# A change to a kernel

A Trainium2 kernel in raw Bass. Each change is traced through the code before it is run; then its result is given, and at the end why.

## The reference

~~~python
import numpy as np
import jax
import jax.numpy as jnp
def _softmax(x, axis=-1):
    return jax.nn.softmax(x, axis=axis)
def _gelu(x):
    return jax.nn.gelu(x, approximate=True)
def _silu(x):
    return jax.nn.silu(x)
def _sigmoid(x):
    return jax.nn.sigmoid(x)
def _layernorm(x, axis=-1, eps=1e-5):
    m = jnp.mean(x, axis=axis, keepdims=True)
    v = jnp.var(x, axis=axis, keepdims=True)
    return (x - m) / jnp.sqrt(v + eps)
def _scatter_add(tgt, idx, src, axis=0):
    return tgt.at[idx].add(src)
def _segment_sum(src, seg, n):
    return jax.ops.segment_sum(src, seg, n)
kernel_name = 'mk_conv_preact_d1_conv_nhwc1024_a5e183'
def setup_inputs(seed: int = 0):
    np.random.seed(seed)
    _w = jnp.asarray
    def _rec_inputs():
        import jax
        import jax.numpy as jnp
        _gk = jax.random.key(seed)
        x = -0.0002928 + 1 * jax.random.normal(jax.random.fold_in(_gk, 1), (2, 16, 128, 1024), jnp.float32)
        return x
    x = _rec_inputs()
    def _L0_conv_setup():
        import jax, jax.numpy as jnp
        import numpy as np
        EMBED_DIM = 1024
        NUM_HEADS = 16
        LB_HEADS = 8
        LA_HEADS = 8
        HEAD_DIM = EMBED_DIM // NUM_HEADS
        def _masked_attention(xf, Wq, Wk, Wv, lookahead):
            q = jnp.einsum('bnd,hed->bhne', xf, Wq)
            k = jnp.einsum('bnd,hed->bhne', xf, Wk)
            v = jnp.einsum('bnd,hed->bhne', xf, Wv)
            scale = 1.0 / jnp.sqrt(jnp.asarray(q.shape[-1], q.dtype))
            s = jnp.einsum('bhqe,bhke->bhqk', q, k) * scale
            n = s.shape[-1]
            i = jnp.arange(n)
            mask = i[:, None] <= i[None, :] if lookahead else i[:, None] >= i[None, :]
            s = jnp.where(mask, s, jnp.finfo(s.dtype).min)
            p = jax.nn.softmax(s, axis=-1)
            return jnp.einsum('bhqk,bhke->bhqe', p, v)
        key = jax.random.key(seed)
        ks = jax.random.split(key, 8)
        B, T, F, D = (2, 16, 128, EMBED_DIM)
        def xavier(k, shape):
            fan_out, fan_in = (shape[-2], shape[-1])
            lim = float(np.sqrt(6.0 / (fan_in + fan_out)))
            return jax.random.uniform(k, shape, jnp.float32, -lim, lim)
        return {'x': jax.random.normal(ks[0], (B, T, F, D), jnp.float32), 'Wq_lb': xavier(ks[1], (LB_HEADS, HEAD_DIM, D)), 'Wk_lb': xavier(ks[2], (LB_HEADS, HEAD_DIM, D)), 'Wv_lb': xavier(ks[3], (LB_HEADS, HEAD_DIM, D)), 'Wq_la': xavier(ks[4], (LA_HEADS, HEAD_DIM, D)), 'Wk_la': xavier(ks[5], (LA_HEADS, HEAD_DIM, D)), 'Wv_la': xavier(ks[6], (LA_HEADS, HEAD_DIM, D)), 'Wo': xavier(ks[7], (D, D))}
    _L0_conv_all = _L0_conv_setup()
    _L0_conv_in = {k: v for k, v in _L0_conv_all.items() if k in ('Wq_lb', 'Wk_lb', 'Wv_lb', 'Wq_la', 'Wk_la', 'Wv_la', 'Wo', )}
    del _L0_conv_all
    return {
        "x": x,
        "L0_conv_Wq_lb": _L0_conv_in["Wq_lb"],
        "L0_conv_Wk_lb": _L0_conv_in["Wk_lb"],
        "L0_conv_Wv_lb": _L0_conv_in["Wv_lb"],
        "L0_conv_Wq_la": _L0_conv_in["Wq_la"],
        "L0_conv_Wk_la": _L0_conv_in["Wk_la"],
        "L0_conv_Wv_la": _L0_conv_in["Wv_la"],
        "L0_conv_Wo": _L0_conv_in["Wo"],
    }
def reference(x, L0_conv_Wq_lb, L0_conv_Wk_lb, L0_conv_Wv_lb, L0_conv_Wq_la, L0_conv_Wk_la, L0_conv_Wv_la, L0_conv_Wo):
    import jax
    import jax.numpy as jnp
    def _L0_conv_ref(x, Wq_lb, Wk_lb, Wv_lb, Wq_la, Wk_la, Wv_la, Wo):
        import jax, jax.numpy as jnp
        import numpy as np
        EMBED_DIM = 1024
        NUM_HEADS = 16
        LB_HEADS = 8
        LA_HEADS = 8
        HEAD_DIM = EMBED_DIM // NUM_HEADS
        def _masked_attention(xf, Wq, Wk, Wv, lookahead):
            q = jnp.einsum('bnd,hed->bhne', xf, Wq)
            k = jnp.einsum('bnd,hed->bhne', xf, Wk)
            v = jnp.einsum('bnd,hed->bhne', xf, Wv)
            scale = 1.0 / jnp.sqrt(jnp.asarray(q.shape[-1], q.dtype))
            s = jnp.einsum('bhqe,bhke->bhqk', q, k) * scale
            n = s.shape[-1]
            i = jnp.arange(n)
            mask = i[:, None] <= i[None, :] if lookahead else i[:, None] >= i[None, :]
            s = jnp.where(mask, s, jnp.finfo(s.dtype).min)
            p = jax.nn.softmax(s, axis=-1)
            return jnp.einsum('bhqk,bhke->bhqe', p, v)
        B, T, F, D = x.shape
        xf = x.reshape(B, T * F, D)
        o_lb = _masked_attention(xf, Wq_lb, Wk_lb, Wv_lb, lookahead=False)
        o_la = _masked_attention(xf, Wq_la, Wk_la, Wv_la, lookahead=True)
        o = jnp.concatenate([o_lb, o_la], axis=1)
        o = o.reshape(B, T * F, D)
        out = jnp.einsum('bnd,od->bno', o, Wo)
        return out.reshape(B, T, F, D)
    def _gn(v, G=32, eps=1e-5):
        B_, H_, W_, C_ = v.shape
        g = v.reshape(B_, H_, W_, G, C_ // G)
        m = jnp.mean(g, axis=(1, 2, 4), keepdims=True)
        s = jnp.var(g, axis=(1, 2, 4), keepdims=True)
        return ((g - m) / jnp.sqrt(s + eps)).reshape(v.shape)
    def _ln_c(v, eps=1e-6):
        m = jnp.mean(v, axis=-1, keepdims=True)
        s = jnp.var(v, axis=-1, keepdims=True)
        return (v - m) / jnp.sqrt(s + eps)
    def _ln_t(v, eps=1e-5):
        m = jnp.mean(v, axis=-1, keepdims=True)
        s = jnp.var(v, axis=-1, keepdims=True)
        return (v - m) / jnp.sqrt(s + eps)
    def _to_tokens(v):
        B_, H_, W_, C_ = v.shape
        return v.reshape(B_, H_ * W_, C_)
    def _from_tokens(t, like):
        return t.reshape(like.shape)
    x = x + _L0_conv_ref(_gn(x), L0_conv_Wq_lb, L0_conv_Wk_lb, L0_conv_Wv_lb, L0_conv_Wq_la, L0_conv_Wk_la, L0_conv_Wv_la, L0_conv_Wo)
    return x
_drawn_inputs = setup_inputs
def setup_inputs(seed=0):
    import zlib
    import numpy as np
    out = dict(_drawn_inputs(seed))
    spreads = {}
    factors = {}
    for name, (base, spread) in spreads.items():
        noise = np.random.default_rng([zlib.crc32(name.encode()), seed]).standard_normal(out[name].shape)
        drawn = base * np.exp(spread * noise) if base else spread * noise
        out[name] = jnp.asarray(drawn.astype(out[name].dtype))
    for name, factor in factors.items():
        out[name] = (out[name] * factor).astype(out[name].dtype)
    return out
~~~

## The kernel

This version passes the check below. Parts that the changes do not touch are left out, as marked.

~~~python
from contextlib import ExitStack
import concourse.bass as bass
from concourse import mybir
F32 = mybir.dt.float32
F32R = mybir.dt.float32r
BF16 = mybir.dt.bfloat16
ALU = mybir.AluOpType
ACT = mybir.ActivationFunctionType
AX = mybir.AxisListType
P = 128
B = 2
T = 2048
D = 1024
E = 64
HEADS = 8
KINDS = 2
LB, LA = 0, 1
G_HEADS = KINDS * B * HEADS
NC = D // P
NQ = 512
GROUP = 32
GN_EPS = 1e-5
SCALE = float(E) ** -0.5
MASKED = -1.0e30
def reached(eng, sem, value):
    if isinstance(value, int) and value <= 0:
        return
    eng.wait_ge(sem, value)
BLOCKS = 16
PAIR_BLOCKS = 8
V_RAWS = 4
# ... lines 32 to 37 stand in the diff
            return ctx.enter_context(nc.sbuf_tensor(name, shape, dt))
        def sem(name):
# ... lines 40 to 46 stand in the diff
        vh = sb("vh", [P, NC, NQ], F32R)
        vl = sb("vl", [P, NC, NQ], F32R)
# ... lines 49 to 64 stand in the diff
        channel_ready = sem("channel_ready")
        mean_summed = sem("mean_summed")
        spread_ready = sem("spread_ready")
        var_summed = sem("var_summed")
        var_ready = sem("var_ready")
# ... lines 70 to 76 stand in the diff
        out_a = sem("out_a")
        out_d = sem("out_d")
        stored_a = [sem(f"stored_a{n}") for n in range(2)]
        stored_d = [sem(f"stored_d{n}") for n in range(2)]
        def blocks(eng, final, body):
            for u in range(2):
                body(u, u, True)
            turns = PAIR_BLOCKS // 2 - final
            with eng.Fori(1, turns) as m:
                for u in range(2):
# ... lines 87 to 97 stand in the diff
        def _(sp):
# ... lines 99 to 124 stand in the diff
                                  4 * u + q, n * 4 + tile(b, kind, q))
# ... lines 126 to 168 stand in the diff
                                        stop=(c == NC - 1 and w is wl))
                            last.then_inc(tile_done, 1)
# ... lines 171 to 180 left out
        def split_block(eng, high, u, r, freed):
            reached(eng, tile_done, freed)
            if high:
                eng.wait_ge(w_loaded, r * 16 + 16)
                eng.activation(wh[:, u, :, :], w_raw[:, :].rearrange("p (c e) -> p c e", c=NC),
                               ACT.Copy).then_inc(w_high, 1)
            else:
                eng.wait_ge(w_high, r + 1)
                eng.tensor_tensor(wl[:, u, :, :], w_raw[:, :].rearrange("p (c e) -> p c e", c=NC),
                                  wh[:, u, :, :].bitcast(F32), ALU.subtract).then_inc(w_low, 1)
# ... lines 191 to 197 stand in the diff
                    eng.wait_ge(w_loaded, 16 * (r + 1))
                    eng.activation(vh[:, cs, :], src, ACT.Copy).then_inc(w_high, 1)
                else:
                    eng.wait_ge(w_high, r + 1)
# ... lines 202 to 209 left out
        def weights_and_tiles(eng, high, b):
            stage, stored, done = (stage_a, stored_a, out_a) if high else (stage_d, stored_d, out_d)
            copy = eng.copy if high else eng.tensor_copy
            odd = 0 if high else 1
# ... lines 214 to 238 stand in the diff
            nc.vector.memset(average[:, :], 0.0).then_inc(average_ready, 1)
            dve.wait_ge(average_ready, 1)
# ... lines 241 to 281 stand in the diff
M_UNITS = 40
AHEAD = 3
# ... lines 284 to 297 stand in the diff
        t -= 4 * (s + 1)
        s += 1
    over = t - 4 * s
    qb, j = (s, t) if kind == LB else (STAGES - 1 - s, TOK - 1 - t)
    if over < 0:
        return s, t, qb, j, 0, NQ, None
    if kind == LB:
        return s, t, qb, j, over * P, NQ - over * P, over * P
    return s, t, qb, j, 0, NQ - over * P, NQ - (over + 1) * P
def max_unit(kind, n):
# ... lines 308 to 317 left out
    return (s, r, m, TOK - 1 - 4 * s - r, T - hi, hi - lo,
            None if diagonal is None else T - keys)
# ... lines 320 to 334 stand in the diff
            if at == t and has_next:
                plan.append(("split", True, u))
# ... lines 337 to 342 stand in the diff
    return ([("split", False, u) for u in range(RAW_UNITS)]
            + [("max", False, n) for n in range(4)] + [("shift", False, 0)]
# ... lines 345 to 347 left out
def attend(nc, x_res, wo, qk_s, v_s, out):
    with ExitStack() as ctx:
        def sb(name, shape, dt=F32):
            return ctx.enter_context(nc.sbuf_tensor(name, shape, dt))
        def sem(name):
            return ctx.enter_context(nc.semaphore(name))
# ... lines 354 to 359 left out
        raw = sb("raw", [P, 2, HALF])
        probs = sb("probs", [P, 4, NQ])
# ... lines 362 to 367 stand in the diff
        o_low = sb("o_low", [P, JP, RR], F32R)
        wo_h = sb("wo_h", [P, JP, D], F32R)
        wo_l = sb("wo_l", [P, JP, D], F32R)
        res = sb("res", [P, 2, NQ])
# ... lines 372 to 378 left out
        def bank(name):
            return ctx.enter_context(nc.psum_tensor(name, [P, NQ], F32))
        scores = [bank(f"scores{n}") for n in range(4)]
        max_bank = [bank(f"max{n}") for n in range(2)]
# ... lines 383 to 389 stand in the diff
        cleared = sem("cleared")
        eye_made = sem("eye_made")
# ... lines 392 to 400 left out
        exp_done = sem("exp_done")
        high_act = sem("high_act")
        high_dve = sem("high_dve")
        low_pool = sem("low_pool")
# ... lines 405 to 411 stand in the diff
        projected = sem("projected")
        added = sem("added")
        stored = sem("stored")
        def pairs(eng, body):
            body(0, LB, LB)
# ... lines 417 to 423 stand in the diff
            for step, _, n in prologue():
                do(step, LB, 0, 0, n)
            def pair(i, kind, then):
                for p in range(2):
                    of = kind if p == 0 else then
                    following = (i, 1) if p == 0 else (i + 1, 0)
                    has_before = p == 1 or not isinstance(i, int) or i > 0
                    for step, later, n in slots(of is not None, has_before):
                        if later:
                            do(step, of, *following, n)
# ... lines 434 to 453 stand in the diff
            def load_raw(i, p, kind):
                row = i + kind * PAIRS // 2
                for u in range(RAW_UNITS):
                    slot = (p * RAW_UNITS + u) % 2
# ... lines 458 to 470 left out
            def residual(g):
                reached(sp, stored, g * 16)
                sp.dma_start(res[:, :, :].rearrange("p a n -> p (a n)"),
                             x_res[bass.ds(g, 1)].rearrange("a p d -> (a p) d")).then_inc(res_loaded, 16)
            def rows_out(g):
# ... lines 476 to 491 stand in the diff
                        residual(before + 1)
            pairs(sp, pair)
            rows_out(G_HEADS - 1)
            sp.wait_ge(stored, 16 * G_HEADS)
        @block.gpsimd
        def _(pool):
# ... lines 498 to 507 left out
            def do(step, kind, i, p, n):
                if step == "split":
# ... lines 510 to 516 stand in the diff
                                                      q1[0:E, p, cols].bitcast(F32), ALU.subtract)
                    elif n < 4:
                        low = k1[E:P, p, cols]
                        ins = nc.gpsimd.tensor_tensor(low, raw[E:P, slot, :], low.bitcast(F32), ALU.subtract)
                    else:
                        ins = nc.gpsimd.tensor_tensor(
                            v[:, p, :, 2 * E:3 * E], raw[:, slot, :].rearrange("p (t e) -> p t e", e=E),
# ... lines 524 to 530 stand in the diff
                    nc.gpsimd.tensor_tensor(p_low[:, n % 4, 0:cols], probs[:, n % 4, 0:cols],
                                            p_high[:, n % 4, 0:cols].bitcast(F32),
                                            ALU.subtract).then_inc(low_pool, 1)
                elif step == "round":
                    pool.wait_ge(o_high_ready, count(i, p, 1, 0))
                    nc.gpsimd.tensor_tensor(o_low[:, :, :], o_full[:, :, :], o_high[:, :, :].bitcast(F32),
                                            ALU.subtract).then_inc(o_low_ready, 1)
# ... lines 538 to 547 stand in the diff
                    act.wait_ge(raw_loaded[slot], 32 * (i * RAW_UNITS + ((p * RAW_UNITS + n) // 2 + 1)))
# ... lines 549 to 559 left out
                elif step == "shift":
                    act.wait_ge(row_ready, count(i, p, STAGES, n + 1))
                    qb = n if kind == LB else STAGES - 1 - n
                    nc.scalar.activation(q2[E:E + 1, p, qb * NQ:(qb + 1) * NQ], side[E:E + 1, :],
                                         ACT.Copy).then_inc(shift_ready, 1)
                elif step == "scores":
                    cols = score_tile(kind, n)[5]
                    act.wait_ge(scored, count(i, p, S_TILES, n + 1))
# ... lines 568 to 574 stand in the diff
                elif step == "values":
                    s, at = score_tile(kind, n)[:2]
                    if at == 4 * (s + 1) - 1:
# ... lines 578 to 583 stand in the diff
                    nc.scalar.activation(o_high[:, :, :], o_full[:, :, :], ACT.Copy).then_inc(o_high_ready, 1)
            heads(act, do)
        @block.vector
        def _(dve):
            for p in range(2):
# ... lines 589 to 591 left out
                nc.vector.memset(v[:, p, :, 3 * E:VC].bitcast(F32), 0.0).then_inc(cleared, 1)
            dve.wait_ge(cleared, 8)
            for p in range(2):
                nc.vector.memset(k2[E:E + 1, p, :].bitcast(F32), 1.0).then_inc(cleared, 1)
# ... lines 596 to 605 stand in the diff
                    dve.wait_ge(max_scored, count(i, p, M_UNITS, n + 1))
                    nc.vector.tensor_reduce(part_max[:, s % 2, r, m:m + 1], max_bank[n % 2][:, 0:cols],
                                            AX.X, ALU.max).then_inc(max_read, 1)
                    if r == 3 and m == s:
                        dve.wait_ge(max_read, count(i, p, M_UNITS, n + 1))
                        nc.vector.tensor_reduce(minus_max[:, s % 2, :], part_max[:, s % 2, :, 0:s + 1],
# ... lines 612 to 643 stand in the diff
                    dve.wait_ge(res_loaded, 16 * count(i, p, 1, 0))
                    nc.vector.tensor_tensor(res[:, half, :], side[:, :], res[:, half, :],
                                            ALU.add).then_inc(added, 1)
            heads(dve, do)
        @block.tensor
        def _(pe):
            pe.wait_ge(consts, 4)
            pe.wait_ge(cleared, 10)
            def do(step, kind, i, p, n):
# ... lines 653 to 665 left out
                elif step == "shift":
# ... lines 667 to 670 left out
                    for r in range(4):
                        at = r if kind == LB else 3 - r
                        last = nc.tensor.matmul(side[:, at * P:(at + 1) * P],
                                                minus_max[:, n % 2, r:r + 1].broadcast_to([P, P]),
                                                eye_r[:, :], start=True, stop=True)
                    last.then_inc(row_ready, 1)
                elif step == "scores":
# ... lines 678 to 685 stand in the diff
                    queries = slice(qb * NQ + col, qb * NQ + col + cols)
# ... lines 687 to 730 left out
def kernel(**inputs):
# ... lines 732 to 739 left out
    weights = {w: f32(inputs[f"L0_conv_{w}"]) for w in
               ("Wq_lb", "Wk_lb", "Wv_lb", "Wq_la", "Wk_la", "Wv_la", "Wo")}
# ... lines 742 to 752 left out
    qk_s = nc.dram_tensor("qk_s", (G_HEADS, P, T), F32, kind="Internal").ap()
    v_s = nc.dram_tensor("v_s", (G_HEADS, P, TOK, E), F32, kind="Internal").ap()
# ... lines 755 to 757 left out
    rows = result.results[0]["out"].reshape(KINDS, B, HEADS, P, D).transpose(1, 0, 2, 3, 4)
    return rows.reshape(x.shape)
~~~

## The check

Each version is built for the chip and then run in the instruction-level simulator with its race detector on. The run must end, and the outputs must be finite and agree with the reference within bounds. A version can fail by a data race, a semaphore race, a deadlock, NaN or inf, wrong values, a read of memory that it has not written, or a refusal by the build. The simulator fills memory that was never written with NaN and refuses most reads of bytes that still belong to an earlier tile.

## Change 1, to the kernel above

~~~diff
--- before.py
+++ after.py
@@ -32,6 +32,9 @@
 TOK = T // P
 TILES_KIND = PAIR_BLOCKS * (T // NQ) + TOK
 RAWS_KIND = PAIR_BLOCKS + V_RAWS
+HALF = T // 2
+X_UNITS = 2 * NC
+X_SLOTS = 4
 def project(nc, xT, wqk, wv, qk_s, v_s):
     with ExitStack() as ctx:
         def sb(name, shape, dt=F32):
@@ -40,7 +43,7 @@
             return ctx.enter_context(nc.semaphore(name))
         xh = sb("xh", [P, NC, T], F32R)
         xl = sb("xl", [P, NC, T], F32R)
-        xs = sb("xs", [P, 2, T])
+        xs = sb("xs", [P, X_SLOTS, HALF])
         w_raw = sb("w_raw", [P, D])
         wh = sb("wh", [P, 2, NC, P], F32R)
         wl = sb("wl", [P, 2, NC, P], F32R)
@@ -49,16 +52,17 @@
         stage_a = sb("stage_a", [P, 2, NQ])
         stage_d = sb("stage_d", [P, 2, NQ])
         average = sb("average", [P, P])
-        stats = sb("stats", [P, 2, T // NQ, 6])
-        channel = sb("channel", [P, 2, 2])
-        centre = sb("centre", [P, 2, 1])
-        spread = sb("spread", [P, 2, 1])
-        group_mean = sb("group_mean", [P, 2, 1])
-        group_var = sb("group_var", [P, 2, 1])
-        deviation = sb("deviation", [P, 2, 1])
-        inverse = sb("inverse", [P, 2, 1])
+        stats = sb("stats", [P, NC, T // NQ, 6])
+        channel = sb("channel", [P, NC, 2])
+        centre = sb("centre", [P, NC])
+        square = sb("square", [P, NC])
+        spread = sb("spread", [P, NC])
+        group_mean = sb("group_mean", [P, NC])
+        group_var = sb("group_var", [P, NC])
+        deviation = sb("deviation", [P, NC])
+        inverse = sb("inverse", [P, NC])
         bank = [ctx.enter_context(nc.psum_tensor(f"proj{n}", [P, NQ], F32)) for n in range(8)]
-        x_loaded = [sem(f"x_loaded{n}") for n in range(2)]
+        x_loaded = [sem(f"x_loaded{n}") for n in range(X_SLOTS)]
         w_loaded = sem("w_loaded")
         average_ready = sem("average_ready")
         dve_step = sem("dve_step")
@@ -70,7 +74,9 @@
         deviation_ready = sem("deviation_ready")
         x_normal = sem("x_normal")
         x_high = sem("x_high")
-        x_low = sem("x_low")
+        x_low_pool = sem("x_low_pool")
+        x_low_dve = sem("x_low_dve")
+        x_counted = sem("x_counted")
         w_high = sem("w_high")
         w_low = sem("w_low")
         tile_done = sem("tile_done")
@@ -87,11 +93,13 @@
                     body(2 * m + u, u, True)
             if final:
                 for u in range(2):
-                    body(2 * turns + u, u, u == 0)
+                    body(2 * turns + u, u, False)
         def tile(b, kind, t):
             return (b * KINDS + kind) * TILES_KIND + t
         def raw(b, kind, r):
-            return (b * KINDS + kind) * RAWS_KIND + r
+            return 2 + (b * KINDS + kind) * RAWS_KIND + r
+        def x_unit(b, again, h):
+            return (2 * b + again) * X_UNITS + h
         V_TILES = PAIR_BLOCKS * (T // NQ)
         block = ctx.enter_context(nc.Block())
         @block.sync
@@ -99,26 +107,38 @@
             def load_w(src, r):
                 reached(sp, w_low, r)
                 sp.dma_start(w_raw[:, :], src).then_inc(w_loaded, 16)
-            def load_x(n):
-                reached(sp, x_low, n - 1)
-                sp.dma_start(xs[:, n % 2, :], xT[n // NC, n % NC]).then_inc(x_loaded[n % 2], 16)
+            def load_x(b, again, h):
+                n = x_unit(b, again, h)
+                k, earlier = n - X_SLOTS, (n - X_SLOTS) // X_UNITS
+                if k >= 0 and earlier % 2 == 0:
+                    sp.wait_ge(x_counted, earlier // 2 * X_UNITS + k % X_UNITS + 1)
+                elif k >= 0:
+                    sp.wait_ge((x_low_pool, x_low_dve)[k % 2],
+                               earlier // 2 * NC + k % X_UNITS // 2 + 1)
+                src = xT[b, h // 2][:, (h % 2) * HALF:(h % 2 + 1) * HALF]
+                sp.dma_start(xs[:, n % X_SLOTS, :], src).then_inc(x_loaded[n % X_SLOTS], 16)
             def store(dst, t, n):
                 done, stage, stored = ((out_a, stage_a, stored_a), (out_d, stage_d, stored_d))[t % 2]
                 slot = (t // 2) % 2
                 sp.wait_ge(done, n // 2 + 1)
                 sp.dma_start(dst, stage[:, slot, :]).then_inc(stored[slot], 16)
-            load_w(wqk[0], 0)
+            for h in range(X_SLOTS):
+                load_x(0, False, h)
+            for n in range(2):
+                load_w(wqk[n], n)
+            for h in range(X_SLOTS, X_UNITS):
+                load_x(0, False, h)
             for b in range(B):
-                for c in range(NC):
-                    load_x(b * NC + c)
+                for h in range(X_UNITS):
+                    load_x(b, True, h)
                 for kind in range(KINDS):
                     for r in range(V_RAWS):
-                        load_w(wv[kind, r], raw(b, kind, 1 + r))
+                        load_w(wv[kind, r], raw(b, kind, r))
                     def one(n, u, more, b=b, kind=kind):
                         if more:
-                            following = (n + (kind * PAIR_BLOCKS + 1)) % BLOCKS
-                            load_w(wqk[bass.ds(following, 1)].rearrange("a p d -> (a p) d"),
-                                   n + raw(b, kind, V_RAWS + 1))
+                            later = (n + (kind * PAIR_BLOCKS + 2)) % BLOCKS
+                            load_w(wqk[bass.ds(later, 1)].rearrange("a p d -> (a p) d"),
+                                   n + raw(b, kind, V_RAWS))
                         row = n // 4 * (B * 4) + n % 4 + (kind * 2 * B + b) * 4
                         for q in range(T // NQ):
                             store(qk_s[bass.ds(row, 1), :, q * NQ:(q + 1) * NQ].rearrange("a p t -> (a p) t"),
@@ -126,43 +146,61 @@
                     blocks(sp, b == B - 1 and kind == KINDS - 1, one)
                     for t in range(TOK):
                         heads = v_s[(kind * B + b) * HEADS:(kind * B + b + 1) * HEADS, :, t, :]
+                        if b == 0 and kind == 0:
+                            load_x(1, False, t)
                         store(heads.rearrange("h p e -> p h e"), t, tile(b, kind, V_TILES + t))
             for s in (*stored_a, *stored_d):
                 sp.wait_ge(s, 16 * (B * KINDS * TILES_KIND // 4))
+        def low_x(eng, b, h, done):
+            slot, cols = x_unit(b, True, h) % X_SLOTS, slice((h % 2) * HALF, (h % 2 + 1) * HALF)
+            eng.wait_ge(x_high, b * X_UNITS + h + 1)
+            eng.tensor_tensor(xl[:, h // 2, cols], xs[:, slot, :], xh[:, h // 2, cols].bitcast(F32),
+                              ALU.subtract).then_inc(done, 1)
         @block.gpsimd
         def _(pool):
-            for n in range(B * NC):
-                pool.wait_ge(x_high, n + 1)
-                nc.gpsimd.tensor_tensor(xl[:, n % NC, :], xs[:, n % 2, :], xh[:, n % NC, :].bitcast(F32),
-                                        ALU.subtract).then_inc(x_low, 1)
+            for b in range(B):
+                for h in range(0, X_UNITS, 2):
+                    low_x(pool, b, h, x_low_pool)
         @block.tensor
         def _(pe):
-            def stat_mean(n):
-                pe.wait_ge(channel_ready, n + 1)
-                nc.tensor.matmul(bank[6][:, 0:1], average[:, :], channel[:, n % 2, 0:1],
-                                 start=True, stop=True).then_inc(mean_summed, 1)
-            def stat_var(n):
-                pe.wait_ge(spread_ready, n + 1)
-                nc.tensor.matmul(bank[7][:, 0:1], average[:, :], spread[:, n % 2, :],
-                                 start=True, stop=True).then_inc(var_summed, 1)
+            products = ((wh, xh), (wh, xl), (wl, xh))
             pe.wait_ge(average_ready, 5)
             for b in range(B):
                 reached(pe, out_a, tile(b, 0, 0) // 2)
                 reached(pe, out_d, tile(b, 0, 0) // 2)
-                for c in range(NC):
-                    stat_mean(b * NC + c)
-                    stat_var(b * NC + c)
-                pe.wait_ge(x_low, (b + 1) * NC)
-                pe.wait_ge(var_ready, (b + 1) * NC)
+                pe.wait_ge(channel_ready, b + 1)
+                nc.tensor.matmul(bank[6][:, 0:NC], average[:, :], channel[:, :, 0],
+                                 start=True, stop=True).then_inc(mean_summed, 1)
+                pe.wait_ge(spread_ready, b + 1)
+                nc.tensor.matmul(bank[7][:, 0:NC], average[:, :], spread[:, :],
+                                 start=True, stop=True).then_inc(var_summed, 1)
+                def both_first_blocks(b=b):
+                    pe.wait_ge(w_low, raw(b, 0, 0))
+                    pe.wait_ge(var_ready, b + 1)
+                    for c in range(NC):
+                        pe.wait_ge(x_low_pool, b * NC + c + 1)
+                        pe.wait_ge(x_low_dve, b * NC + c + 1)
+                        for t in range(8):
+                            for w, x in products:
+                                last = nc.tensor.matmul(
+                                    bank[t][:, :], w[:, t // 4, c, :], x[:, c, t % 4 * NQ:(t % 4 + 1) * NQ],
+                                    start=(c == 0 and w is wh and x is xh),
+                                    stop=(c == NC - 1 and w is wl))
+                            if c == NC - 1:
+                                last.then_inc(tile_done, 1)
                 for kind in range(KINDS):
                     def one(n, u, more, b=b, kind=kind):
-                        first = isinstance(n, int) and n == 0
-                        pe.wait_ge(w_low, raw(b, kind, 1) if first else n + raw(b, kind, V_RAWS + 1))
+                        first = isinstance(n, int) and n < 2
+                        if first and kind == 0:
+                            if n == 0:
+                                both_first_blocks()
+                            return
+                        pe.wait_ge(w_low, raw(b, kind, n - 1) if first else n + raw(b, kind, V_RAWS - 1))
                         for q in range(T // NQ):
                             reached(pe, (out_a, out_d)[q % 2], n * 2 + (tile(b, kind, q) // 2 - 3))
                             cols = slice(q * NQ, (q + 1) * NQ)
                             for c in range(NC):
-                                for w, x in ((wh, xh), (wh, xl), (wl, xh)):
+                                for w, x in products:
                                     last = nc.tensor.matmul(
                                         bank[4 * u + q][:, :], w[:, u, c, :], x[:, c, cols],
                                         start=(c == 0 and w is wh and x is xh),
@@ -191,7 +229,7 @@
         def split_v(eng, high, b, kind):
             reached(eng, tile_done, tile(b, kind, 0))
             for k in range(V_RAWS):
-                r = raw(b, kind, 1 + k)
+                r = raw(b, kind, k)
                 cs = slice(2 * k, 2 * k + 2)
                 src = w_raw[:, :].rearrange("p (c e) -> p c e", c=2)
                 if high:
@@ -214,25 +252,35 @@
             for kind in range(KINDS):
                 split_v(eng, high, b, kind)
                 def one(n, u, more, b=b, kind=kind):
-                    if more:
-                        split_block(eng, high, 1 - u, n + raw(b, kind, V_RAWS + 1),
-                                    n * 4 + tile(b, kind, 0))
                     for q in range(odd, T // NQ, 2):
                         copy_out(eng, 4 * u + q, n * 4 + tile(b, kind, q), stage, stored, done, copy)
+                    if more:
+                        split_block(eng, high, u, n + raw(b, kind, V_RAWS), n * 4 + tile(b, kind, 4))
                 blocks(eng, b == B - 1 and kind == KINDS - 1, one)
                 for t in range(odd, TOK, 2):
+                    if not high and b == 0 and kind == 0:
+                        count_x(1, t - 1)
+                        count_x(1, t)
                     copy_out(eng, t, tile(b, kind, V_TILES + t), stage, stored, done, copy)
+        def count_x(b, h):
+            n = x_unit(b, False, h)
+            nc.vector.wait_ge(x_loaded[n % X_SLOTS], 16 * (n // X_SLOTS + 1))
+            for q in range(2):
+                last = nc.vector.bn_stats(stats[:, h // 2, 2 * (h % 2) + q, :],
+                                          xs[:, n % X_SLOTS, q * NQ:(q + 1) * NQ])
+            last.then_inc(x_counted, 1)
         @block.scalar
         def _(act):
-            split_block(act, True, 0, 0, 0)
+            for u in range(2):
+                split_block(act, True, u, u, 0)
             for b in range(B):
-                for c in range(NC):
-                    n = b * NC + c
-                    act.wait_ge(var_ready, n + 1)
-                    nc.scalar.activation(deviation[:, n % 2, :], group_var[:, n % 2, :],
-                                         ACT.Sqrt).then_inc(deviation_ready, 1)
-                    act.wait_ge(x_normal, n + 1)
-                    nc.scalar.activation(xh[:, c, :], xs[:, n % 2, :], ACT.Copy).then_inc(x_high, 1)
+                act.wait_ge(var_ready, b + 1)
+                nc.scalar.activation(deviation[:, :], group_var[:, :], ACT.Sqrt).then_inc(deviation_ready, 1)
+                for h in range(X_UNITS):
+                    n = x_unit(b, True, h)
+                    act.wait_ge(x_normal, b * X_UNITS + h + 1)
+                    nc.scalar.activation(xh[:, h // 2, (h % 2) * HALF:(h % 2 + 1) * HALF],
+                                         xs[:, n % X_SLOTS, :], ACT.Copy).then_inc(x_high, 1)
                 weights_and_tiles(act, True, b)
         @block.vector
         def _(dve):
@@ -241,41 +289,41 @@
             for k in range(P // GROUP):
                 part = slice(k * GROUP, (k + 1) * GROUP)
                 nc.vector.memset(average[part, part], 1.0 / GROUP).then_inc(average_ready, 1)
-            split_block(dve, False, 0, 0, 0)
+            for u in range(2):
+                split_block(dve, False, u, u, 0)
             steps = [0]
             def step(ins):
                 steps[0] += 1
                 ins.then_inc(dve_step, 1)
                 dve.wait_ge(dve_step, steps[0])
-            def stats_of(n):
-                dve.wait_ge(x_loaded[n % 2], 16 * (n // 2 + 1))
-                for q in range(T // NQ):
-                    last = nc.vector.bn_stats(stats[:, n % 2, q, :], xs[:, n % 2, q * NQ:(q + 1) * NQ])
-                step(last)
-                nc.vector.bn_aggr(channel[:, n % 2, :], stats[:, n % 2, :, :]).then_inc(channel_ready, 1)
+            for h in range(X_UNITS):
+                count_x(0, h)
             for b in range(B):
-                stats_of(b * NC)
+                dve.wait_ge(x_counted, (b + 1) * X_UNITS)
+                for c in range(NC):
+                    last = nc.vector.bn_aggr(channel[:, c, :], stats[:, c, :, :])
+                last.then_inc(channel_ready, 1)
+                dve.wait_ge(mean_summed, b + 1)
+                step(nc.vector.tensor_copy(group_mean[:, :], bank[6][:, 0:NC]))
+                step(nc.vector.tensor_tensor(centre[:, :], channel[:, :, 0], group_mean[:, :], ALU.subtract))
+                step(nc.vector.tensor_tensor(square[:, :], centre[:, :], centre[:, :], ALU.mult))
+                nc.vector.tensor_tensor(spread[:, :], square[:, :], channel[:, :, 1],
+                                        ALU.add).then_inc(spread_ready, 1)
+                dve.wait_ge(var_summed, b + 1)
+                nc.vector.tensor_scalar(group_var[:, :], bank[7][:, 0:NC], GN_EPS, None,
+                                        ALU.add).then_inc(var_ready, 1)
+                dve.wait_ge(deviation_ready, b + 1)
+                step(nc.vector.reciprocal(inverse[:, :], deviation[:, :]))
                 reached(dve, tile_done, tile(b, 0, 0))
-                for c in range(NC):
-                    n, k = b * NC + c, (b * NC + c) % 2
-                    if c + 1 < NC:
-                        stats_of(n + 1)
-                    dve.wait_ge(mean_summed, n + 1)
-                    step(nc.vector.tensor_copy(group_mean[:, k, :], bank[6][:, 0:1]))
-                    dve.wait_ge(channel_ready, n + 1)
-                    step(nc.vector.tensor_tensor(centre[:, k, :], channel[:, k, 0:1], group_mean[:, k, :],
-                                                 ALU.subtract))
-                    nc.vector.scalar_tensor_tensor(
-                        out=spread[:, k, :], in0=centre[:, k, :], scalar=centre[:, k, 0:1],
-                        in1=channel[:, k, 1:2], op0=ALU.mult, op1=ALU.add).then_inc(spread_ready, 1)
-                    dve.wait_ge(var_summed, n + 1)
-                    nc.vector.tensor_scalar(group_var[:, k, :], bank[7][:, 0:1], GN_EPS, None,
-                                            ALU.add).then_inc(var_ready, 1)
-                    dve.wait_ge(deviation_ready, n + 1)
-                    step(nc.vector.reciprocal(inverse[:, k, :], deviation[:, k, :]))
-                    nc.vector.tensor_scalar(xs[:, k, :], xs[:, k, :], group_mean[:, k, 0:1],
-                                            inverse[:, k, 0:1], ALU.subtract,
+                for h in range(X_UNITS):
+                    n, c = x_unit(b, True, h), h // 2
+                    dve.wait_ge(x_loaded[n % X_SLOTS], 16 * (n // X_SLOTS + 1))
+                    nc.vector.tensor_scalar(xs[:, n % X_SLOTS, :], xs[:, n % X_SLOTS, :],
+                                            group_mean[:, c:c + 1], inverse[:, c:c + 1], ALU.subtract,
                                             ALU.mult).then_inc(x_normal, 1)
+                    if h and h % 2 == 0:
+                        low_x(dve, b, h - 1, x_low_dve)
+                low_x(dve, b, X_UNITS - 1, x_low_dve)
                 weights_and_tiles(dve, False, b)
 STAGES = T // NQ
 S_TILES = 40
@@ -284,14 +332,18 @@
 M_AHEAD = 22
 PAIRS = G_HEADS // 2
 RAW_UNITS = 5
-HALF = T // 2
 RR = T // 16
 JP = 8
 OP_PIECES = 6
 CR_SLOT = {2: 3, 3: 19, 0: 23, 1: 31}
 PREP_SLOT = {0: 1, 1: 3, 2: 5, 3: 8, 4: 10}
-ROUND_SLOT = 1
-OP_SLOT = {0: 7, 1: 8, 2: 9, 3: 12, 4: 13, 5: 14}
+DIVIDE_SLOT = {3: 2, 0: 8, 1: 14, 2: 26}
+ROUND_SLOT = 4
+OP_SLOT = {0: 9, 1: 10, 2: 11, 3: 14, 4: 15, 5: 16}
+WO_UNITS = 16
+WO_SLOT = {w: 12 + 3 * w // 2 for w in range(WO_UNITS)}
+HIGH_DVE = (0,)
+LOW_DVE = (1, 3)
 def score_tile(kind, t):
     s = 0
     while t >= 4 * (s + 1):
@@ -320,15 +372,15 @@
 def slots(has_next, has_before):
     plan = []
     for t in range(S_TILES):
-        def add(step, n):
-            later = n >= 40
-            if has_next or not later:
-                plan.append((step, later, n % 40))
-        add("scores", t + AHEAD)
-        add("max", t + M_AHEAD)
+        for step, n in (("max", t + M_AHEAD), ("scores", t + AHEAD)):
+            if has_next or n < 40:
+                plan.append((step, n >= 40, n % 40))
         for s, at in CR_SLOT.items():
             if at == t and (has_next or s >= 2):
                 plan.append(("shift", s < 2, s))
+        for s, at in DIVIDE_SLOT.items():
+            if at == t and (has_before or s < 3):
+                plan.append(("divide", False, s))
         if t == ROUND_SLOT and has_before:
             plan.append(("round", False, 0))
         for u, at in PREP_SLOT.items():
@@ -337,6 +389,9 @@
         for n, at in OP_SLOT.items():
             if at == t and has_before:
                 plan.append(("project", False, n))
+        for w, at in WO_SLOT.items():
+            if at == t and not has_before:
+                plan.append(("weights", False, w))
         plan.append(("values", False, t))
     return plan
 def prologue():
@@ -362,6 +417,7 @@
         p_high = sb("p_high", [P, 4, NQ], F32R)
         p_low = sb("p_low", [P, 4, NQ], F32R)
         acc_s = sb("acc_s", [P, NQ])
+        inv_c = sb("inv_c", [E, NQ // 32])
         inv = sb("inv", [E, NQ])
         o_full = sb("o_full", [P, JP, RR])
         o_high = sb("o_high", [P, JP, RR], F32R)
@@ -383,7 +439,7 @@
         acc = bank("acc")
         side = bank("side")
         raw_loaded = [sem(f"raw_loaded{n}") for n in range(2)]
-        wo_loaded = sem("wo_loaded")
+        wo_loaded = [sem(f"wo_loaded{n}") for n in range(2)]
         wo_high = sem("wo_high")
         wo_split = sem("wo_split")
         res_loaded = sem("res_loaded")
@@ -405,7 +461,7 @@
         low_dve = sem("low_dve")
         weighed = sem("weighed")
         acc_copied = sem("acc_copied")
-        inv_ready = sem("inv_ready")
+        divide_step = sem("divide_step")
         o_ready = sem("o_ready")
         o_high_ready = sem("o_high_ready")
         o_low_ready = sem("o_low_ready")
@@ -417,7 +473,8 @@
             with eng.Fori(1, PAIRS // 2 - 1) as i:
                 body(i, LB, LB)
             body(PAIRS // 2 - 1, LB, LA)
-            with eng.Fori(PAIRS // 2, PAIRS - 1) as i:
+            body(PAIRS // 2, LA, LA)
+            with eng.Fori(PAIRS // 2 + 1, PAIRS - 1) as i:
                 body(i, LA, LA)
             body(PAIRS - 1, LA, None)
         def heads(eng, do):
@@ -434,20 +491,28 @@
                         else:
                             do(step, kind, i, p, n)
             pairs(eng, pair)
+            do("divide", LA, PAIRS, 0, 3)
             do("round", None, PAIRS, 0, 0)
             for n in range(OP_PIECES):
                 do("project", None, PAIRS, 0, n)
         def count(i, p, per_head, n):
             return i * (2 * per_head) + (p * per_head + n)
-        def wait_exp(eng, i, p, t):
-            reached(eng, exp_done, count(i, p, S_TILES, t + 1))
-        def wait_high(eng, i, p, t):
-            reached(eng, (high_dve, high_act)[t % 2], count(i, p, S_TILES // 2, t // 2 + 1))
-        def wait_low(eng, i, p, t):
-            if t % 4 == 3:
-                reached(eng, low_dve, count(i, p, S_TILES // 4, t // 4 + 1))
+        def taken(members, n):
+            return n // 4 * len(members) + sum(m <= n % 4 for m in members)
+        HIGH_ACT = tuple(m for m in range(4) if m not in HIGH_DVE)
+        LOW_POOL = tuple(m for m in range(4) if m not in LOW_DVE)
+        def wait_one(eng, sem, members, i, p, n):
+            reached(eng, sem, count(i, p, S_TILES // 4 * len(members), taken(members, n)))
+        def wait_high(eng, i, p, n):
+            if n % 4 in HIGH_DVE:
+                wait_one(eng, high_dve, HIGH_DVE, i, p, n)
             else:
-                reached(eng, low_pool, count(i, p, S_TILES // 4 * 3, t // 4 * 3 + t % 4 + 1))
+                wait_one(eng, high_act, HIGH_ACT, i, p, n)
+        def wait_low(eng, i, p, n):
+            if n % 4 in LOW_DVE:
+                wait_one(eng, low_dve, LOW_DVE, i, p, n)
+            else:
+                wait_one(eng, low_pool, LOW_POOL, i, p, n)
         block = ctx.enter_context(nc.Block())
         @block.sync
         def _(sp):
@@ -476,16 +541,19 @@
                 sp.wait_ge(added, g * 2 + 2)
                 sp.dma_start(out[bass.ds(g, 1)].rearrange("a p d -> (a p) d"),
                              res[:, :, :].rearrange("p a n -> p (a n)")).then_inc(stored, 16)
-            for k in range(JP):
-                reached(sp, wo_split, k)
-                sp.dma_start(o_full[:, :, :].rearrange("p j r -> p (j r)"), wo[:, k, :]).then_inc(wo_loaded, 16)
             load_raw(0, 0, LB)
-            residual(0)
             def pair(i, kind, then):
                 for p in range(2):
                     of = kind if p == 0 else then
                     if of is not None:
                         load_raw(*((i, 1) if p == 0 else (i + 1, 0)), of)
+                    if isinstance(i, int) and i == 0 and p == 0:
+                        for w in range(WO_UNITS):
+                            reached(sp, wo_split, w - 1)
+                            sp.dma_start(res[:, w % 2, :],
+                                         wo[:, w // 2, (w % 2) * NQ:(w % 2 + 1) * NQ]).then_inc(wo_loaded[w % 2], 16)
+                        sp.wait_ge(wo_split, WO_UNITS)
+                        residual(0)
                     if p == 1 or not isinstance(i, int) or i > 0:
                         before = 2 * i + (p - 1)
                         rows_out(before)
@@ -510,7 +578,9 @@
                     slot = (p * RAW_UNITS + n) % 2
                     pool.wait_ge(act_split, count(i, p, RAW_UNITS, n + 1))
                     before = PREP_SLOT[n] + AHEAD
-                    wait_low(pool, i, p, before - (before % 4 == 3) - S_TILES)
+                    while before % 4 in LOW_DVE:
+                        before -= 1
+                    wait_low(pool, i, p, before - S_TILES)
                     cols = slice((n % 2) * HALF, (n % 2 + 1) * HALF)
                     if n < 2:
                         ins = nc.gpsimd.tensor_tensor(q2[0:E, p, cols], raw[0:E, slot, :],
@@ -524,7 +594,7 @@
                             v[:, p, :, 0:E].bitcast(F32), ALU.subtract)
                     ins.then_inc(pool_split, 1)
                     pool.wait_ge(pool_split, count(i, p, RAW_UNITS, n + 1))
-                elif step == "scores" and n % 4 != 3:
+                elif step == "scores" and n % 4 in LOW_POOL:
                     wait_high(pool, i, p, n)
                     cols = score_tile(kind, n)[5]
                     reached(pool, weighed, count(i, p, S_TILES, n - 3))
@@ -538,10 +608,6 @@
             heads(pool, do)
         @block.scalar
         def _(act):
-            for k in range(JP):
-                act.wait_ge(wo_loaded, 16 * (k + 1))
-                nc.scalar.activation(wo_h[:, k, :], o_full[:, :, :].rearrange("p j r -> p (j r)"),
-                                     ACT.Copy).then_inc(wo_high, 1)
             def do(step, kind, i, p, n):
                 if step == "split":
                     slot = (p * RAW_UNITS + n) % 2
@@ -568,7 +634,7 @@
                     wait_low(act, i, p, n - 4)
                     nc.scalar.activation(probs[:, n % 4, 0:cols], scores[n % 4][:, 0:cols], ACT.Exp,
                                          scale=SCALE).then_inc(exp_done, 1)
-                    if n % 2:
+                    if n % 4 in HIGH_ACT:
                         reached(act, weighed, count(i, p, S_TILES, n - 3))
                         nc.scalar.activation(p_high[:, n % 4, 0:cols], scores[n % 4][:, 0:cols], ACT.Exp,
                                              scale=SCALE).then_inc(high_act, 1)
@@ -578,6 +644,10 @@
                         act.wait_ge(weighed, count(i, p, S_TILES, n + 1))
                         reached(act, o_ready, count(i, p, STAGES, s))
                         nc.scalar.activation(acc_s[:, :], acc[:, :], ACT.Copy).then_inc(acc_copied, 1)
+                elif step == "weights":
+                    act.wait_ge(wo_loaded[n % 2], 16 * (n // 2 + 1))
+                    nc.scalar.activation(wo_h[:, n // 2, (n % 2) * NQ:(n % 2 + 1) * NQ], res[:, n % 2, :],
+                                         ACT.Copy).then_inc(wo_high, 1)
                 elif step == "round":
                     act.wait_ge(o_ready, count(i, p, STAGES, 0))
                     reached(act, projected, count(i, p, 2, -2))
@@ -596,10 +666,10 @@
             dve.wait_ge(eye_made, 4)
             nc.vector.tensor_copy(eye_r[:, :], eye[:, :]).then_inc(consts, 1)
             nc.vector.tensor_copy(eye_b[:, :], eye[:, :]).then_inc(consts, 1)
-            for k in range(JP):
-                dve.wait_ge(wo_high, k + 1)
-                nc.vector.tensor_tensor(wo_l[:, k, :], o_full[:, :, :].rearrange("p j r -> p (j r)"),
-                                        wo_h[:, k, :].bitcast(F32), ALU.subtract).then_inc(wo_split, 1)
+            def div_kind(kind, i, p, n):
+                if n == 3 and p == 0 and isinstance(i, int) and i == PAIRS // 2:
+                    return LB
+                return kind
             def do(step, kind, i, p, n):
                 if step == "max":
                     s, r, m, _, _, cols, _ = max_unit(kind, n)
@@ -612,32 +682,43 @@
                                                 AX.X, ALU.max, negate=True).then_inc(max_ready, 1)
                 elif step == "scores":
                     cols = score_tile(kind, n)[5]
-                    if n % 2 == 0:
-                        wait_exp(dve, i, p, n)
+                    if n % 4 in HIGH_DVE:
+                        dve.wait_ge(exp_done, count(i, p, S_TILES, n + 1))
                         reached(dve, weighed, count(i, p, S_TILES, n - 3))
                         nc.vector.tensor_copy(p_high[:, n % 4, 0:cols],
                                               probs[:, n % 4, 0:cols]).then_inc(high_dve, 1)
-                    if n % 4 == 3:
+                    if n % 4 in LOW_DVE:
                         wait_high(dve, i, p, n)
                         reached(dve, weighed, count(i, p, S_TILES, n - 3))
                         nc.vector.tensor_tensor(p_low[:, n % 4, 0:cols], probs[:, n % 4, 0:cols],
                                                 p_high[:, n % 4, 0:cols].bitcast(F32),
                                                 ALU.subtract).then_inc(low_dve, 1)
-                elif step == "values":
-                    s, at, qb = score_tile(kind, n)[:3]
-                    if at == 4 * (s + 1) - 1:
-                        dve.wait_ge(acc_copied, count(i, p, STAGES, s + 1))
-                        nc.vector.reciprocal(inv[:, :], acc_s[E:P, :]).then_inc(inv_ready, 1)
-                        dve.wait_ge(inv_ready, count(i, p, STAGES, s + 1))
-                        if s == 0:
-                            reached(dve, o_low_ready, count(i, p, 1, 0))
-                        rows = slice(qb * NQ // 16, (qb + 1) * NQ // 16)
-                        for a in range(2):
-                            top = acc_s[0:E, :].rearrange("e (r j a) -> e a j r", j=JP, a=2)[:, a]
-                            below_ = inv[:, :].rearrange("e (r j a) -> e a j r", j=JP, a=2)[:, a]
-                            last = nc.vector.tensor_tensor(o_full[a * E:(a + 1) * E, :, rows], top, below_,
-                                                           ALU.mult)
-                        last.then_inc(o_ready, 1)
+                elif step == "weights":
+                    part = (slice(None), n // 2, slice((n % 2) * NQ, (n % 2 + 1) * NQ))
+                    dve.wait_ge(wo_high, n + 1)
+                    nc.vector.tensor_tensor(wo_l[part], res[:, n % 2, :], wo_h[part].bitcast(F32),
+                                            ALU.subtract).then_inc(wo_split, 1)
+                elif step == "divide":
+                    done = count(i, p, STAGES, n + 1) if n < 3 else count(i, p, STAGES, 0)
+                    steps = (done - 1) * 3
+                    dve.wait_ge(acc_copied, done)
+                    nc.vector.transpose(inv[:, :], acc_s[E:P, :]).then_inc(divide_step, 1)
+                    dve.wait_ge(divide_step, steps + 1)
+                    nc.vector.reciprocal(inv_c[:, :], inv[:, :].rearrange("e (b c) -> e b c", c=32)[:, :, 0]
+                                         ).then_inc(divide_step, 1)
+                    dve.wait_ge(divide_step, steps + 2)
+                    nc.vector.transpose(inv[:, :], inv_c[:, :].rearrange("e (b c) -> e b c", c=1)
+                                        .broadcast_to([E, NQ // 32, 32])).then_inc(divide_step, 1)
+                    dve.wait_ge(divide_step, steps + 3)
+                    if n == 0:
+                        reached(dve, o_low_ready, count(i, p, 1, 0))
+                    qb = n if div_kind(kind, i, p, n) == LB else STAGES - 1 - n
+                    rows = slice(qb * NQ // 16, (qb + 1) * NQ // 16)
+                    for a in range(2):
+                        sums, by = (x.rearrange("e (r j a) -> e a j r", j=JP, a=2)[:, a]
+                                    for x in (acc_s[0:E, :], inv[:, :]))
+                        last = nc.vector.tensor_tensor(o_full[a * E:(a + 1) * E, :, rows], sums, by, ALU.mult)
+                    last.then_inc(o_ready, 1)
                 elif step == "project" and n % 3 == 2:
                     half = n // 3
                     dve.wait_ge(projected, count(i, p, 2, half - 1))
@@ -678,8 +759,8 @@
                     s, at, qb, j, col, cols, square = score_tile(kind, n)
                     if at == 0:
                         pe.wait_ge(shift_ready, count(i, p, STAGES, s + 1))
-                    if n % 2:
-                        reached(pe, high_act, count(i, p, S_TILES // 2, n // 2 - 1))
+                    if n % 4 in HIGH_ACT:
+                        wait_one(pe, high_act, HIGH_ACT, i, p, n - 4)
                     else:
                         reached(pe, exp_done, count(i, p, S_TILES, n - 3))
                     keys = slice(j * P, (j + 1) * P)
~~~

### Trace

1. Hunks in order.
 - Constants and `project` buffers: `xs` becomes four half-row slots, statistics hold all eight chunks, and `x_low` splits into `x_low_pool` and `x_low_dve`, with `x_counted` added.
 - `blocks`, `raw`, `x_unit`: the final pair passes `more=False` twice, and two weight blocks come first in the raw numbering.
 - SP: new load order. Pool/PE: halves of `xl`, one matmul per statistic, `both_first_blocks` on eight banks.
 - `split_v`, `weights_and_tiles`, `count_x`, ACT and DVE bodies follow suit.
 - `attend` slots: `divide` and `weights` steps; `max` before `scores`; `round` and `project` moved.
 - `attend` data: `inv_c`, `wo` staged in `res`, the high/low parts redistributed, one LA pair peeled, the reciprocal done through two transposes.

2. Space in `project`: `xh`, `xl` 131072; `xs` 4*1024*4 = 16384; `w_raw` 4096; `wh`, `wl` 16384; `vh`, `vl` 32768; stages 8192; `average` 512. That is 209408. `stats` 768, `channel` 64 and seven 32-byte vectors add 1056, giving 210464. The Trainium skill's SBUF page puts about 208 KiB (212992) at a kernel's disposal, so it fits. `attend` gains 64 bytes.

3. Can an `xs` slot be overwritten early? For `x_unit(0,True,0)`, n=16, k=12, earlier=0: the wait is `x_counted` 13, the count of unit 12. For n=20, k=16, earlier=1: `x_low_pool` 1, which follows unit 0's low part. For n=21: `x_low_dve` 1. For n=32: k=28, `x_low_pool` 7; n=36: k=32, earlier=2, `x_counted` 17. For n=63: k=59, earlier=3, `x_low_dve` 8+11//2+1=14, unit 11 of batch 1. Each value names the slot's last use, and both low parts wait for `x_high`, so ACT's read is covered too.

4. Does that order deadlock? DVE's `low_x(dve, b, h - 1, ...)` at h=2 releases unit 1 before normalisation asks for unit 5. During the V tiles, SP loads t before storing t; at t=5 it needs `x_counted` 18, made by DVE at its t=1 visit. DVE at t=1 needs loads 0 and 1, and SP gets past store 0 on ACT's copy alone. At t=15 SP needs count 28, reached at DVE's t=11 visit. No cycle.

5. Statistics. `channel[:, :, 0]` is [128,8] against `average`, output `bank[6][:, 0:NC]`, inside one bank. `bn_aggr` waits for `x_counted` 16 or 32. DVE reads `channel` after `mean_summed`, which PE gives after `channel_ready`. `square` and `centre` go through `step`, and `var_ready` follows both bank reads. `both_first_blocks` waits for `var_ready`, so banks 6 and 7 are free; the others were covered by `out_a` and `out_d`. In batch 1, `xh` is rewritten only after `tile_done` reaches tile(1,0,0).

6. Weight numbering. Indices 0 and 1 are the first blocks; `raw(b,kind,0..3)` are V; `4+n` holds block n+2. PE at n=2 waits 2+raw(b,kind,3)=raw(b,kind,5), one past index 4. Kind 1, n=0 waits raw(b,1,-1)=raw(b,0,11), one past block 0's index 10. Batch 1 waits raw(1,0,0)=26, covering the two blocks loaded at n=6 and 7. At the end n=7 waits 38+10=48, and exactly indices 0 to 47 exist, because both final bodies load nothing.

7. Could `wh[:, u]` be replaced while in use? The split waits for `n * 4 + tile(b, kind, 4)`: at n=0 four tiles, meaning all chunks of block 0. Tiles 4 to 7 use u=1. In `both_first_blocks` each bank starts only at c=0 with `wh`, `xh`; the eight groups sit in different banks, so no start flag clears another group's bits. Chunk c waits for c+1 on both low semaphores, which are halves 2c and 2c+1. SP stores block n after loading for n, while DVE splits after copying block n; SP's next load then waits for that split. No circular wait appears.

8. `wo` staging. `weights` steps run only in head 0, slots 12 to 34. SP first finishes `load_raw` for head 1, whose splits lie in slots 1 to 10, so it arrives. Load w waits `wo_split` w-1, which frees slot w%2. Then `sp.wait_ge(wo_split, WO_UNITS)` guards `residual(0)`. Does PE read `wo_l` before it is complete? PE's lines are left out, but `round` gives an order: DVE's weights precede divide 3 of head 1, whose `o_ready` feeds ACT, Pool's `o_low_ready`, then the projection. If the projection takes `o_low` behind that semaphore, the order holds.

9. High and low tiles. `taken((1,2,3), n)` at n=0,1,2,3,4 gives 0,1,2,3,3; at n=-4 it gives -3, the previous head's tile 36. PE's score bank waits `high_act` for n%4 in 1,2,3, so ACT's second read is covered; for n%4=0, `exp_done` suffices because DVE reads `probs`. ACT overwrites `probs` and `p_high` after `wait_low` n-4 and `weighed`; the low part itself waits for the high part. Pool's loop turns prep slots 4,6,8,11,13 into 4,6,8,10,12, all of them Pool tiles already issued.

10. Divide timing. `acc_s` is filled after tiles 3, 11, 23 and 39; divides stand at 8, 14, 26 and the next head's 2. ACT's next copy waits `o_ready` count s. For head 0, n=0: done=1, steps=0; head 1, n=3: done=4, steps=9, after three divides. The last call has done=128, the total of 32 heads. `round` at 4 follows divide 3; divide 0 at 8 waits for `o_low_ready`, so `o_full` is not overwritten early.

11. Is the stage's row block right across the kind change? At i=8, p=0, n=3 the previous head is LB, and `div_kind` returns LB; `body(PAIRS // 2, LA, LA)` makes i an integer there. The loop is then 9 to 14 and the last body 15. All other heads share their predecessor's kind.

12. The reciprocal by transposes. The Trainium skill says DVE transposes independent 32x32 blocks. Rows 64 to 127 of `acc_s` hold equal denominators d, as the earlier row-wise use implies. After the first transpose `inv[32a+x, 32b+y]` = d[32b+x]. Column 0 of each block gives `inv_c[32a+x, b]` = 1/d[32b+x], shape [64,16]. Transposing the broadcast gives `inv[32a+y, 32b+x]` = 1/d[32b+x]: exactly the needed row. Each stage waits on `divide_step`. The second call pairs a [64,16,32] step-0 input with a [64,512] output; the element count agrees, but whether the builder accepts that shape pair cannot be read from the code. It stays a residual risk.

13. `side`: shifts at 3, 19, 23, 31; projections now at 9-11 and 14-16, still between 3 and 19, so the order of bank users is unchanged. Score stage 2 starts at slot 9 after the shift at 3, whose last max unit 23 is at slot 1; stage 3 at 21 follows unit 39 at 17. Swapping `max` and `scores` leaves these intact.

14. Weighing: no fault was found in counts, slots or order. The riskiest new access is the broadcast transpose; values close by step 12 and ordering by `dve.wait_ge(divide_step, steps + 2)`. The `xs` ring closes by SP's two waits. The forecast is a pass, with a build refusal at the transpose as the chief alternative.

Verdict before the run: it passes the check (chance of passing: 80 in 100).

### Result

The version passed the check.

## Why change 1 passed

A near version gave wrong values:

~~~text
output 0 (2, 16, 128, 1024): relative error 4.374e-02 (under 2e-2 is asked for); farthest at (1, 7, 0, 208): 0.4517190754413605 for -2.6102213859558105
~~~

From that version to this one:

~~~diff
--- before.py
+++ after.py
@@ -474,5 +474,6 @@
                 body(i, LB, LB)
             body(PAIRS // 2 - 1, LB, LA)
-            with eng.Fori(PAIRS // 2, PAIRS - 1) as i:
+            body(PAIRS // 2, LA, LA)
+            with eng.Fori(PAIRS // 2 + 1, PAIRS - 1) as i:
                 body(i, LA, LA)
             body(PAIRS - 1, LA, None)
@@ -667,5 +668,5 @@
             nc.vector.tensor_copy(eye_b[:, :], eye[:, :]).then_inc(consts, 1)
             def div_kind(kind, i, p, n):
-                if n == 3 and isinstance(i, int) and (i, p) == (PAIRS // 2, 0):
+                if n == 3 and p == 0 and isinstance(i, int) and i == PAIRS // 2:
                     return LB
                 return kind
~~~

The easiest break is the deferred `divide` of stage 3. It runs in the next head at slot 2, and `qb = n if div_kind(kind, i, p, n) == LB else STAGES - 1 - n` needs the previous head's kind. Kinds differ only at i = 8, p = 0: head 15 is LB, head 16 is LA. `div_kind` recognises that pair only through `isinstance(i, int)`.

In the near version pair 8 was the first trip of `with eng.Fori(PAIRS // 2, PAIRS - 1) as i:`, where one body serves every trip and `i` is no Python integer. The LA kind was kept, so `qb` became 0 instead of 3. Head 15's stage 3 then went to `o_full` rows 0 to 31, over stage 0, while rows 96 to 127 kept head 14's values. No semaphore is affected, so the result is finite and wrong.

The message fits: (1, 7, 0, 208) is batch 1, LB head 7, row 0, which is head 15 after the `transpose(1, 0, 2, 3, 4)` in `kernel`.

`body(PAIRS // 2, LA, LA)` makes i the integer 8, and the loop starts at 9. The rewritten test in `div_kind` has the same truth value for integers; peeling the pair is what repairs it. The rule comes from the code, and the message's coordinates confirm it.

The trace in hindsight. The forecast was right. Step 11 decided it: it names i=8, p=0, n=3, the previous head being LB, and quotes `body(PAIRS // 2, LA, LA)` as what makes i an integer. The near version's failure lies exactly there.

Step 14 ranked the broadcast transpose as the riskiest access rather than the kind change; the near version shows the kind change was a real break.

Step 12's open doubt, whether the build accepts the [64,16,32] step-0 input with a [64,512] output, is settled for the build and the simulator; a chip run is not run. Step 8's projection order rested on left-out PE lines; the simulator's race detector reported nothing against it.

To carry over. When work is deferred into the next head and its row block depends on the previous head's kind, check the boundary head, and check that a Python test such as `isinstance(i, int)` can be true there rather than inside a `Fori` body.
